# A change to a kernel

A Trainium2 kernel in raw Bass. Each change is traced through the code before it is run; then its result is given, and at the end why.

## The inputs

The reference program's inputs, by name, type and shape:

~~~text
L0_attn_x: float32 [2, 2048, 256]
L0_attn_Wq: float32 [256, 256]
L0_attn_Wk: float32 [256, 256]
L0_attn_Wv: float32 [256, 256]
L0_attn_Wu: float32 [256, 256]
L0_attn_Wo: float32 [256, 256]
L0_ffn_W_r: float32 [256, 256]
L0_ffn_W_k: float32 [256, 256]
L0_ffn_W_v: float32 [256, 256]
L0_ffn_mu_r: float32 [256]
L0_ffn_mu_k: float32 [256]
~~~

## The kernel

This version passes the check below. Parts that the changes do not touch are left out, as marked.

~~~python
from contextlib import ExitStack
import concourse.bass as bass
from concourse import mybir
F32 = mybir.dt.float32
F32R = mybir.dt.float32r
I32 = mybir.dt.int32
ALU = mybir.AluOpType
ACT = mybir.ActivationFunctionType
AX_X = mybir.AxisListType.X
P = 128
D = 256
HALVES = D // P
HEAD = 16
HEADS = D // HEAD
TILES = 4
BLOCK = TILES * P
ROW = TILES * D
BANK = 512
LN_EPS = 1e-5
NORM_EPS = 1e-12
RSQRT_MAGIC = 0x5F3759DF
STEP_SCALE = 0.375 ** 0.2
CUBIC_B = -2.2515998
CUBIC_C = 2.281366
HELD = 5
FFN_W = ("ffn_k", "ffn_r", "ffn_v")
ATT_W = ("k", "u", "q")
FFN = [(1, b) for b in range(8)] + [(2, b) for b in range(8)]
def macaron(nc, x, w_t, mu_r, mu_k, out):
    tokens = x.shape[0]
    batches, seq = 2, tokens // 2
    NB = tokens // BLOCK
    BB = seq // BLOCK
    assert x.shape[1] == D and NB == 8 and BB == 4
    with ExitStack() as ctx:
        def sb(name, shape, dt=F32):
            return ctx.enter_context(nc.sbuf_tensor(name, shape, dt))
        def sem(name):
            return ctx.enter_context(nc.semaphore(name))
# ... lines 40 to 42 left out
        raw_ffn = silu_u[:, 4 * ROW:4 * ROW + 2 * HALVES * D].rearrange("p (n c e) -> p n c e", n=2, c=HALVES)
        raw_att = q_store[:, 3 * ROW:3 * ROW + 3 * HALVES * D].rearrange("p (n c e) -> p n c e", n=3, c=HALVES)
        wv = sb("wv", [P, HALVES, D])
        ffn_hi = sb("ffn_hi", [P, 3, HALVES, D], F32R)
        ffn_lo = sb("ffn_lo", [P, 3, HALVES, D], F32R)
# ... lines 48 to 74 left out
        mix = sb("mix", [P, 2, HALVES, BLOCK])
        mix_k_hi = sb("mix_k_hi", [P, HALVES, BLOCK], F32R)
        mix_k_lo = sb("mix_k_lo", [P, HALVES, BLOCK], F32R)
        mix_r_hi = sb("mix_r_hi", [P, HALVES, BLOCK], F32R)
        mix_r_lo = sb("mix_r_lo", [P, HALVES, BLOCK], F32R)
        act_k = sb("act_k", [P, HALVES, BLOCK])
        act_hi = sb("act_hi", [P, HALVES, BLOCK], F32R)
        act_lo = sb("act_lo", [P, HALVES, BLOCK], F32R)
# ... lines 83 to 101 left out
        psK = ctx.enter_context(nc.psum_tensor("psK", [P, 2, BANK], F32))
        psRV = ctx.enter_context(nc.psum_tensor("psRV", [P, 2, BANK], F32))
        psA = ctx.enter_context(nc.psum_tensor("psA", [P, 2, BANK], F32))
        psX = ctx.enter_context(nc.psum_tensor("psX", [P, 2, BANK], F32))
        s_x0 = [sem(f"s_x0_{t}") for t in range(TILES)]
        s_x_in = [sem(f"s_x_in_{b}") for b in range(NB)]
        s_w_in = {name: sem(f"s_w_in_{name}") for name in (*FFN_W, *ATT_W, "v", "o")}
# ... lines 109 to 114 left out
        s_wmean = sem("s_wmean")
        s_wcen = sem("s_wcen")
        s_ffn_hi = sem("s_ffn_hi")
        s_ffn_lo = [sem(f"s_ffn_lo_{name}") for name in FFN_W]
# ... lines 119 to 128 left out
        s_mix = sem("s_mix")
        s_halo = sem("s_halo")
        s_hi_k = sem("s_hi_k")
        s_hi_r = sem("s_hi_r")
        s_lo_k = sem("s_lo_k")
        s_lo_r = sem("s_lo_r")
        s_k = sem("s_k")
        s_relu = sem("s_relu")
        s_act_hi = sem("s_act_hi")
        s_sq = sem("s_sq")
        s_act = sem("s_act")
        s_act_lo = sem("s_act_lo")
# ... lines 141 to 186 left out
        NEWTON_OPS = 8
        LAST = len(FFN) - 1
        PLAIN = 12
        def lows(n):
            return 2 * (n + 1) - 2 * (n >= PLAIN)
        def row(tile, block, start=0, n=ROW):
            return tile[:, block * ROW + start:block * ROW + start + n]
        def tile_row(tile, block, t):
            return row(tile, block, t * D, D)
        def q_half(a, m):
            return row(q_store, a % HELD, m * BLOCK, BLOCK)
        def added(n):
            stage, b = FFN[n]
            return (s_x1 if stage == 1 else s_x3), 2 * (b + 1)
        def mix_part(n, rk, h):
            return 4 * n + (2 * rk + h if n == 0 else 2 * h + rk) + 1
        xn_vector = {0: (0, 1, 2)}
        def normalized(n, t):
            vector = t in xn_vector.get(n, ())
            tiles = sorted((m, u) for m in range(n + 1) for u in range(TILES)
                           if (u in xn_vector.get(m, ())) == vector)
            return (s_xn0 if vector else s_xn), tiles.index((n, t)) + 1
        def prev_part(n, rk, h):
            return mix_part(n, rk, h) + n + 1
        def gate_of(n):
            if n > NB and n % 2:
                return k_tok[:].rearrange("p (g t) d -> p g (t d)", g=2)
            return gate[:]
        def last_of(t):
            return (psA, psK)[t % 2][:, t // 2, 0:D]
        def mean_of(name):
            bank, half = {"k": (0, 0), "u": (1, 0), "q": (1, 1), "v": (0, 1)}[name]
            return psX[:, bank, half * D:(half + 1) * D]
        def by_head(ap):
            return ap.rearrange("p (g e) -> p g e", e=HEAD)
        def norm_half(engine, g):
            tiles = by_head(gout[:, 2 * g:2 * g + 2, :].rearrange("p t d -> p (t d)"))
            n = heads // 2
            return engine.tensor_tensor(
                tiles, tiles, head_rn[:, g * n:(g + 1) * n].unsqueeze(2).to_broadcast([P, n, HEAD]), ALU.mult)
        block = ctx.enter_context(nc.Block())
        def raw_of(i):
            return raw_ffn_v[:] if FFN_W[i] == "ffn_v" else raw_ffn[:, i, :, :]
        def weight_rows(name):
            return w_t[name].rearrange("(c p) e -> p c e", p=P)
        @block.sync
        def _(sp):
            def load_x(b):
                sp.dma_start(row(xs, b).rearrange("p (t d) -> p t d", t=TILES),
                             x[b * BLOCK:(b + 1) * BLOCK, :].rearrange("(t p) d -> p t d", p=P)
                             ).then_inc(s_x_in[b], 16)
            def store_x(b):
                sp.wait_ge(s_x3, 2 * (b + 1))
                sp.dma_start(out[b * BLOCK:(b + 1) * BLOCK, :].rearrange("(t p) d -> p t d", p=P),
                             row(xs, b).rearrange("p (t d) -> p t d", t=TILES)).then_inc(s_out, 16)
            for t in (0, 1):
                sp.dma_start(tile_row(xs, 0, t), x[t * P:(t + 1) * P, :]).then_inc(s_x0[t], 16)
            sp.dma_start(raw_ffn[:, 0, :, :], weight_rows("ffn_k")).then_inc(s_w_in["ffn_k"], 16)
            sp.dma_start(raw_att[:, 0, :, :], weight_rows("k")).then_inc(s_w_in["k"], 16)
            load_x(1)
            sp.dma_start(raw_ffn[:, 1, :, :], weight_rows("ffn_r")).then_inc(s_w_in["ffn_r"], 16)
            sp.dma_start(raw_ffn_v[:], weight_rows("ffn_v")).then_inc(s_w_in["ffn_v"], 16)
            for n in (1, 2):
                sp.dma_start(raw_att[:, n, :, :], weight_rows(ATT_W[n])).then_inc(s_w_in[ATT_W[n]], 16)
            sp.dma_start(wv[:], weight_rows("v")).then_inc(s_w_in["v"], 16)
            load_x(2)
            sp.dma_start(wo[:], weight_rows("o")).then_inc(s_w_in["o"], 16)
            for b in range(3, NB):
                load_x(b)
            for b in range(NB - 1):
                store_x(b)
            for t in range(TILES):
                sp.wait_ge(s_x3_last, t + 1)
                sp.dma_start(out[(NB - 1) * BLOCK + t * P:(NB - 1) * BLOCK + (t + 1) * P, :],
                             tile_row(xs, NB - 1, t)).then_inc(s_out, 16)
            sp.wait_ge(s_out, 16 * (NB - 1 + TILES))
        @block.gpsimd
        def _(pool):
            nc.gpsimd.memset(ident[:], 0.0).then_inc(s_const, 1)
            nc.gpsimd.memset(head_mask[:], 1.0 / HEAD).then_inc(s_const, 1)
            nc.gpsimd.memset(minus_half[:], -0.5).then_inc(s_const, 1)
            nc.gpsimd.memset(mean_w[:], 1.0 / D).then_inc(s_const, 1)
            pool.wait_ge(s_const, 4)
            nc.gpsimd.affine_select(out=ident[:], in_=ident[:], compare_op=ALU.not_equal, fill=1.0, base=0,
                                    pattern=[[-1, P]], channel_multiplier=1).then_inc(s_const, 1)
            mask = by_head(head_mask[:])
            nc.gpsimd.affine_select(out=mask, in_=mask, compare_op=ALU.is_ge, fill=0.0, base=0,
                                    pattern=[[-HEAD, P // HEAD], [0, HEAD]],
                                    channel_multiplier=1).then_inc(s_const, 1)
            pool.wait_ge(s_const, 6)
            nc.gpsimd.affine_select(out=mask, in_=mask, compare_op=ALU.is_ge, fill=0.0, base=HEAD - 1,
                                    pattern=[[HEAD, P // HEAD], [0, HEAD]],
                                    channel_multiplier=-1).then_inc(s_const, 1)
            def scales_a(n):
                pool.wait_ge(s_aggA, 4 * (n + 1))
                nc.gpsimd.tensor_scalar(var_epsA[:], meanvarA[:, :, 1], 1.0, LN_EPS, ALU.mult, ALU.add
                                        ).then_inc(s_mvA, 1)
                if n > 0:
                    for t in range(TILES):
                        pool.wait_ge(*normalized(n - 1, t))
                pool.wait_ge(s_mvA, n + 1)
                nc.gpsimd.tensor_tensor(rstdA[:], var_epsA[:], minus_half[:], ALU.pow).then_inc(s_lnA, 1)
                pool.wait_ge(s_lnA, 3 * n + 1)
                nc.gpsimd.tensor_tensor(mean_rstdA[:], meanvarA[:, :, 0], rstdA[:], ALU.mult).then_inc(s_lnA, 1)
                pool.wait_ge(s_lnA, 3 * n + 2)
                nc.gpsimd.tensor_scalar(shiftA[:], mean_rstdA[:], -1.0, 0.0, ALU.mult, ALU.add).then_inc(s_lnA, 1)
            def scales_b(a):
                pool.wait_ge(s_aggB, 4 * (a + 1))
                nc.gpsimd.tensor_scalar(var_epsB[:, a, :], meanvarB[:, :, 1], 1.0, LN_EPS, ALU.mult, ALU.add
                                        ).then_inc(s_mvB, 1)
                pool.wait_ge(s_mvB, a + 1)
                nc.gpsimd.tensor_tensor(rstdB[:, a, :], var_epsB[:, a, :], minus_half[:], ALU.pow).then_inc(s_lnB, 1)
                pool.wait_ge(s_lnB, 2 * a + 1)
                nc.gpsimd.tensor_tensor(rstd2B[:, a, :], rstdB[:, a, :], rstdB[:, a, :],
                                        ALU.mult).then_inc(s_lnB, 1)
            def k_low(n):
                for h in range(HALVES):
                    pool.wait_ge(s_hi_k, 2 * n + h + 1)
                    nc.gpsimd.tensor_tensor(mix_k_lo[:, h, :], mix[:, 0, h, :], mix_k_hi[:, h, :].bitcast(F32),
                                            ALU.subtract).then_inc(s_lo_k, 1)
            def r_low(n):
                for h in range(HALVES):
                    pool.wait_ge(s_hi_r, 2 * n + h + 1)
                    nc.gpsimd.tensor_tensor(mix_r_lo[:, h, :], mix[:, 1, h, :], mix_r_hi[:, h, :].bitcast(F32),
                                            ALU.subtract).then_inc(s_lo_r, 1)
            def act_squares(n):
                for h in range(HALVES):
                    pool.wait_ge(s_act_hi, 2 * n + h + 1)
                    nc.gpsimd.tensor_tensor(act_k[:, h, :], act_k[:, h, :], act_k[:, h, :],
                                            ALU.mult).then_inc(s_sq, 1)
            def act_low(n, squares=True):
                if squares:
                    act_squares(n)
                for h in range(HALVES):
                    pool.wait_ge(s_sq, 2 * n + h + 1)
                    nc.gpsimd.tensor_tensor(act_lo[:, h, :], act_k[:, h, :], act_hi[:, h, :].bitcast(F32),
                                            ALU.subtract).then_inc(s_act_lo, 1)
            def weights_low(which):
                for i in which:
                    pool.wait_ge(s_att_hi, i + 1)
                    nc.gpsimd.tensor_tensor(att_lo[:, :, i, :], raw_att[:, i, :, :],
                                            att_hi[:, :, i, :].bitcast(F32),
                                            ALU.subtract).then_inc(s_att_lo, 1)
            def x1_low(a):
                for g in range(2):
                    pool.wait_ge(s_x1hi, a)
                    nc.gpsimd.tensor_tensor(x1_lo[:, g * BANK:(g + 1) * BANK], row(xs, a, g * BANK, BANK),
                                            x1_hi[:, g * BANK:(g + 1) * BANK].bitcast(F32),
                                            ALU.subtract).then_inc(s_x1lo, 1)
            def kt_low(a):
                for g in range(2):
                    pool.wait_ge(s_kt_hi, 2 * (a - 1) + g + 1)
                    tiles = slice(2 * g, 2 * g + 2)
                    nc.gpsimd.tensor_tensor(k_lo[:, tiles, :], k_tok[:, tiles, :], k_hi[:, tiles, :].bitcast(F32),
                                            ALU.subtract).then_inc(s_kt_lo, 1)
            def norm_second(j):
                pool.wait_ge(s_rn, j + 1)
                pool.wait_ge(s_gu, 2 * j + 2)
                norm_half(nc.gpsimd, 1).then_inc(s_gn1, 1)
            def act_low2(n):
                for h in range(HALVES):
                    pool.wait_ge(s_act, 2 * (n - NB) + h + 1)
                    nc.gpsimd.tensor_tensor(act_lo[:, h, :], act_k[:, h, :], act_hi[:, h, :].bitcast(F32),
                                            ALU.subtract).then_inc(s_act_lo, 1)
            def add_ffn2(n):
                b = FFN[n][1]
                for g in range(2):
                    pool.wait_ge(s_gated, 2 * n + g + 1)
                    xb = row(xs, b, g * BANK, BANK)
                    nc.gpsimd.tensor_tensor(xb, xb, gate_of(n)[:, g, :], ALU.add).then_inc(s_x3, 1)
            scales_a(0)
            pool.wait_ge(s_ffn_hi, 1)
            pool.wait_ge(*normalized(0, 2))
            nc.gpsimd.tensor_tensor(ffn_lo[:, 0, :, :], raw_of(0), ffn_hi[:, 0, :, :].bitcast(F32),
                                    ALU.subtract).then_inc(s_ffn_lo[0], 1)
            scales_a(1)
            r_low(0)
            act_squares(0)
            scales_a(2)
            k_low(1)
            weights_low((0, 1, 2))
            scales_b(0)
            for i in range(1, 6):
                act_low(i)
                k_low(i + 1)
                if i > 1:
                    kt_low(i - 1)
                scales_a(i + 2)
                scales_b(i)
                x1_low(i)
                if i == 2:
                    pool.wait_ge(s_wo_hi, 1)
                    nc.gpsimd.tensor_tensor(wo_lo[:], wo[:], wo_hi[:].bitcast(F32), ALU.subtract).then_inc(s_wo_lo, 1)
            norm_second(0)
            act_low(6)
            k_low(7)
            kt_low(5)
# ... lines 384 to 415 left out
            k_low(15)
            pool.wait_ge(s_lo_r, 2 * len(FFN))
            add_ffn2(14)
        @block.scalar
        def _(act):
            for t in (2, 3):
                act.dma_start(tile_row(xs, 0, t), x[t * P:(t + 1) * P, :]).then_inc(s_x0[t], 16)
            for rk, given in enumerate((mu_k, mu_r)):
                act.dma_start(mu_rows[rk:rk + 1, :], given.rearrange("p h -> (p h)").unsqueeze(0)).then_inc(s_mu_in, 16)
            def ffn_weight_high(i):
                act.wait_ge(s_w_in[FFN_W[i]], 16)
                nc.scalar.activation(ffn_hi[:, i, :, :], raw_of(i), ACT.Identity).then_inc(s_ffn_hi, 1)
            def att_weight_high(i):
                act.wait_ge(s_wcen, i + 1)
                nc.scalar.activation(att_hi[:, :, i, :], raw_att[:, i, :, :],
                                     ACT.Identity).then_inc(s_att_hi, 1)
            def normalize(n, tiles=range(TILES)):
                b = FFN[n][1]
                act.wait_ge(s_lnA, 3 * (n + 1))
                if n > 0:
                    act.wait_ge(s_tA, 2 * n)
                for t in tiles:
                    if t in xn_vector.get(n, ()):
                        continue
                    nc.scalar.activation(xn[:, t, :], tile_row(xs, b, t), ACT.Identity,
                                         bias=shiftA[:, t:t + 1], scale=rstdA[:, t:t + 1]).then_inc(s_xn, 1)
            def first_column(n):
                stage, b = FFN[n]
                act.wait_ge(s_halo, n + 1)
                nc.scalar.activation(mix[:, :, :, 0], halo[:, 0 if b % BB == 0 else stage, :, :],
                                     ACT.Copy).then_inc(s_prev, 1)
            def previous_part(n, rk, h):
                act.wait_ge(s_tA, 2 * n + h + 1)
                nc.scalar.activation(mix[:, rk, h, 1:BLOCK], psA[:, h, 0:BLOCK - 1], ACT.Copy,
                                     scale=one_mu[:, rk, h:h + 1]).then_inc(s_prev, 1)
            def previous(n, halves=range(HALVES)):
                act.wait_ge(s_lo_k, 2 * n)
                act.wait_ge(s_lo_r, 2 * n)
                if 0 in halves:
                    first_column(n)
                for h in halves:
                    for rk in range(2):
                        previous_part(n, rk, h)
            def mix_high(n, rk, halves=range(HALVES)):
                hi, done, used = ((mix_k_hi, s_hi_k, s_k), (mix_r_hi, s_hi_r, s_r))[rk]
                if n > 0:
                    act.wait_ge(used, 2 * n)
                for h in halves:
                    act.wait_ge(s_mix, mix_part(n, rk, h))
                    nc.scalar.activation(hi[:, h, :], mix[:, rk, h, :], ACT.Identity).then_inc(done, 1)
            def activate_k(n, halves=range(HALVES)):
                for h in halves:
                    act.wait_ge(s_k, 2 * n + h + 1)
                    if n > 0 and h == 0:
                        act.wait_ge(s_act_lo, 2 * n)
                    nc.scalar.activation(act_k[:, h, :], psK[:, h, :], ACT.Relu).then_inc(s_relu, 1)
                    if n > 0 and h == 0:
                        act.wait_ge(s_v, 2 * n)
                    act.wait_ge(s_relu, 2 * n + h + 1)
                    nc.scalar.activation(act_hi[:, h, :], act_k[:, h, :], ACT.Square).then_inc(s_act_hi, 1)
            def activate_k2(n):
                for h in range(HALVES):
                    act.wait_ge(s_k, 2 * n + h + 1)
                    if h == 0:
                        act.wait_ge(s_act_lo, lows(n - 1))
                        act.wait_ge(s_v, 2 * n)
                    nc.scalar.activation(act_k[:, h, :], psK[:, h, :], ACT.Relu).then_inc(s_relu, 1)
                    act.wait_ge(s_relu, 2 * n + h + 1)
                    if n != PLAIN:
                        nc.scalar.activation(act_hi[:, h, :], act_k[:, h, :], ACT.Square).then_inc(s_act_hi, 1)
                        if n < PLAIN:
                            act.wait_ge(s_act_hi, lows(n - 1) + h + 1)
                    if n <= PLAIN:
                        nc.scalar.activation(act_k[:, h, :], act_k[:, h, :], ACT.Square).then_inc(s_act, 1)
            def sigmoid_r(n, g):
                act.wait_ge(s_r, 2 * n + g + 1)
                if n > 0 and g == 0 and n != NB + 1:
                    act.wait_ge(*added(n - 2 if n > NB else n - 1))
                nc.scalar.activation(gate_of(n)[:, g, :], psRV[:, g, :], ACT.Sigmoid).then_inc(s_gate, 1)
            def x2_high(a):
                for h in range(HALVES):
                    act.wait_ge(s_tB, 2 * a + h + 1)
                    if a > 0 and h == 0:
                        act.wait_ge(s_q, 2 * a)
                    nc.scalar.activation(x2_hi[:, h, :], psX[:, h, :], ACT.Identity).then_inc(s_x2hi, 1)
            def x1_high(a):
                act.wait_ge(s_x1, 2 * (a + 1))
                act.wait_ge(s_gt, a)
                nc.scalar.activation(x1_hi[:], row(xs, a), ACT.Identity).then_inc(s_x1hi, 1)
            def kt_high(a, g):
                act.wait_ge(s_kt, 4 * a + 2 * g + 2)
                tiles = slice(2 * g, 2 * g + 2)
                nc.scalar.activation(k_hi[:, tiles, :], k_tok[:, tiles, :], ACT.Identity).then_inc(s_kt_hi, 1)
# ... lines 509 to 523 left out
            def relu_q(a):
                for m in range(HALVES):
                    act.wait_ge(s_q, 2 * a + m + 1)
                    nc.scalar.activation(q_half(a, m), psX[:, m, :], ACT.Relu).then_inc(s_relu_q, 1)
            def square_heads(j):
                ps = psA if j < BB else psK
                for g in range(2):
                    act.wait_ge(s_o, 2 * j + g + 1)
                    if j > 0 and g == 0:
                        act.wait_ge(s_ss, 2 * j)
                    nc.scalar.activation(squares[:, g, :], ps[:, g, :], ACT.Square,
                                         scale=float(HEAD) ** -0.5).then_inc(s_squares, 1)
            def keep_g_rows(j):
                for h in range(HALVES):
                    act.wait_ge(s_tg, 2 * j + h + 1)
                    if j > 0 and h == 0:
                        act.wait_ge(s_wo, 2 * j)
                    nc.scalar.activation(g_hi[:, h, :], psX[:, h, :], ACT.Identity).then_inc(s_g, 1)
            act.wait_ge(s_zero, 1)
            nc.scalar.activation(warm[:], warm[:], ACT.Sigmoid)
            ffn_weight_high(0)
            normalize(0)
            first_column(0)
            act.wait_ge(s_one_mu, 1)
            for h in range(HALVES):
                previous_part(0, 0, h)
            for h in range(HALVES):
                mix_high(0, 0, (h,))
                previous_part(0, 1, h)
            ffn_weight_high(1)
            ffn_weight_high(2)
            activate_k(0, (0,))
            mix_high(0, 1)
            normalize(1)
            activate_k(0, (1,))
            previous(1)
            sigmoid_r(0, 0)
            sigmoid_r(0, 1)
            mix_high(1, 0)
            att_weight_high(0)
            mix_high(1, 1)
            normalize(2)
            att_weight_high(1)
            att_weight_high(2)
            def front(i, nxt, a):
                activate_k(i)
                if a is not None:
                    x2_high(a)
                if nxt is not None:
                    previous(nxt)
                sigmoid_r(i, 0)
                if nxt is not None:
                    mix_high(nxt, 0)
            for i in range(1, 7):
                front(i, i + 1, i - 1)
# ... lines 579 to 595 left out
                if i == 2:
                    act.wait_ge(s_w_in["o"], 16)
                    nc.scalar.activation(wo_hi[:], wo[:], ACT.Identity).then_inc(s_wo_hi, 1)
                relu_q(i - 1)
# ... lines 600 to 657 left out
            previous(15, (0,))
            sigmoid_r(14, 0)
            previous(15, (1,))
            sigmoid_r(14, 1)
            mix_high(15, 0)
            mix_high(15, 1)
            activate_k2(15)
            sigmoid_r(15, 0)
            sigmoid_r(15, 1)
        @block.vector
        def _(dve):
            nc.vector.memset(warm[:], 0.0).then_inc(s_zero, 1)
            nc.vector.memset(halo[:], 0.0).then_inc(s_halo, 1)
            def ffn_weight_low(i):
                dve.wait_ge(s_ffn_hi, i + 1)
                nc.vector.tensor_tensor(ffn_lo[:, i, :, :], raw_of(i), ffn_hi[:, i, :, :].bitcast(F32),
                                        ALU.subtract).then_inc(s_ffn_lo[i], 1)
            def center_weight(name, means):
                dve.wait_ge(s_wmean, means)
                w = wv[:] if name == "v" else raw_att[:, ATT_W.index(name)]
                nc.vector.tensor_tensor(w, w, mean_of(name).unsqueeze(1).to_broadcast([P, HALVES, D]),
                                        ALU.subtract).then_inc(s_wcen, 1)
            def bn_rows(n, tiles):
                stage, b = FFN[n]
                if n > 0 and 0 in tiles:
                    dve.wait_ge(s_aggA, 4 * n)
                if stage == 2:
                    dve.wait_ge(s_x2, 2 * (b + 1))
                elif b > 0:
                    dve.wait_ge(s_x_in[b], 16)
                for t in tiles:
                    if n == 0:
                        dve.wait_ge(s_x0[t], 16)
                    nc.vector.bn_stats(statsA[:, t, :], tile_row(xs, b, t)).then_inc(s_bnA, 1)
            def bn_all(n):
                if n > 0:
                    dve.wait_ge(s_lnA, 3 * n)
                for t in range(TILES):
                    dve.wait_ge(s_bnA, 4 * n + t + 1)
                    nc.vector.bn_aggr(meanvarA[:, t, :], statsA[:, t, :]).then_inc(s_aggA, 1)
            def stats_a(n):
                bn_rows(n, range(TILES))
                bn_all(n)
            def stats_b(a):
                dve.wait_ge(s_x1, 2 * (a + 1))
                if a > 0:
                    dve.wait_ge(s_mvB, a)
                for t in range(TILES):
                    nc.vector.bn_stats(statsB[:, t, :], tile_row(xs, a, t)).then_inc(s_bnB, 1)
                for t in range(TILES):
                    dve.wait_ge(s_bnB, 4 * a + t + 1)
                    nc.vector.bn_aggr(meanvarB[:, t, :], statsB[:, t, :]).then_inc(s_aggB, 1)
            def mix_one(n, rk, h):
                dve.wait_ge(s_prev, prev_part(n, rk if n == 0 else 1, h))
                m = mix[:, rk, h, :]
                nc.vector.scalar_tensor_tensor(out=m, in0=psA[:, h, :], scalar=mu[:, rk, h:h + 1], in1=m,
                                               op0=ALU.mult, op1=ALU.add).then_inc(s_mix, 1)
            def next_column(n):
                nc.vector.tensor_tensor(halo[:, FFN[n][0], :, :], one_mu[:],
                                        psA[:, :, BLOCK - 1].unsqueeze(1).to_broadcast([P, 2, HALVES]),
                                        ALU.mult).then_inc(s_halo, 1)
            def mix_current(n, halves=range(HALVES)):
                for h in halves:
                    for rk in range(2):
                        mix_one(n, rk, h)
                if HALVES - 1 in halves:
                    next_column(n)
            def r_low(n):
                for h in range(HALVES):
                    dve.wait_ge(s_hi_r, 2 * n + h + 1)
                    nc.vector.tensor_tensor(mix_r_lo[:, h, :], mix[:, 1, h, :], mix_r_hi[:, h, :].bitcast(F32),
                                            ALU.subtract).then_inc(s_lo_r, 1)
            def act_low2(n):
                for h in range(HALVES):
                    dve.wait_ge(s_act_hi, lows(n - 1) + h + 1)
                    nc.vector.scalar_tensor_tensor(out=psK[:, h, :], in0=psK[:, h, :], scalar=0.0, in1=act_k[:, h, :],
                                                   op0=ALU.max, op1=ALU.mult).then_inc(s_act, 1)
                    dve.wait_ge(s_act, 2 * (n - NB) + h + 1)
                    nc.vector.tensor_tensor(act_lo[:, h, :], psK[:, h, :], act_hi[:, h, :].bitcast(F32),
                                            ALU.subtract).then_inc(s_act_lo, 1)
            def gate_ffn(n, g):
                dve.wait_ge(s_v, 2 * n + g + 1)
                nc.vector.scalar_tensor_tensor(out=gate_of(n)[:, g, :], in0=psRV[:, g, :], scalar=0.5, in1=gate_of(n)[:, g, :],
                                               op0=ALU.mult, op1=ALU.mult).then_inc(s_gated, 1)
            def add_ffn1(n, g):
                b = FFN[n][1]
                dve.wait_ge(s_gated, 2 * n + g + 1)
                xb = row(xs, b, g * BANK, BANK)
                nc.vector.tensor_tensor(xb, xb, gate_of(n)[:, g, :], ALU.add).then_inc(s_x1, 1)
            def x2_low(a):
                for h in range(HALVES):
                    dve.wait_ge(s_x2hi, 2 * a + h + 1)
                    nc.vector.tensor_tensor(x2_lo[:, h, :], psX[:, h, :], x2_hi[:, h, :].bitcast(F32),
                                            ALU.subtract).then_inc(s_x2lo, 1)
            def silu(a, t):
                dve.wait_ge(s_sig, 4 * a + t + 1)
                su = tile_row(silu_u, a % HELD, t)
                nc.vector.scalar_tensor_tensor(out=su, in0=(psX, psK)[t // 2][:, t % 2, D:2 * D],
                                               scalar=rstdB[:, a, t:t + 1], in1=su, op0=ALU.mult,
                                               op1=ALU.mult).then_inc(s_silu, 1)
            def g_low(j):
                for h in range(HALVES):
                    dve.wait_ge(s_g, 2 * j + h + 1)
                    nc.vector.tensor_tensor(g_lo[:, h, :], psX[:, h, :], g_hi[:, h, :].bitcast(F32),
                                            ALU.subtract).then_inc(s_g_lo, 1)
            def keep_g(a):
                dve.wait_ge(s_gt, a + 1)
# ... lines 765 to 772 left out
            def mask_kv(batch):
                dve.wait_ge(s_kv, batch + 1)
                nc.vector.tensor_tensor(kv_bd[:, batch, :, :],
                                        (psA, psRV)[batch][:, 1, 0:D].rearrange("p (h e) -> p h e", h=HALVES),
                                        head_mask[:].unsqueeze(1).to_broadcast([P, HALVES, P]),
                                        ALU.mult).then_inc(s_kvbd, 1)
            def gate_heads(j):
                ps = psA if j < BB else psK
                for g in range(2):
                    dve.wait_ge(s_squares, 2 * j + g + 1)
                    if j > 0 and g == 0:
                        dve.wait_ge(s_tg, 2 * j)
                    nc.vector.tensor_tensor(gout[:, 2 * g:2 * g + 2, :].rearrange("p t d -> p (t d)"), ps[:, g, :],
                                            row(silu_u, j % HELD, g * BANK, BANK), ALU.mult).then_inc(s_gu, 1)
# ... lines 787 to 793 left out
                def then(ins):
                    step[0] += 1
                    ins.then_inc(s_newton, 1)
                    dve.wait_ge(s_newton, j * NEWTON_OPS + step[0])
# ... lines 798 to 819 left out
            def add_attention(j):
                for g in range(2):
                    dve.wait_ge(s_wo, 2 * j + g + 1)
                    xb = row(xs, j, g * BANK, BANK)
                    nc.vector.tensor_tensor(xb, xb, psX[:, g, :], ALU.add).then_inc(s_x2, 1)
            def finish_last():
                for t in range(TILES):
# ... lines 827 to 833 left out
                    nc.vector.tensor_tensor(xb, xb, gated, ALU.add).then_inc(s_x3_last, 1)
            def normalize_some(n):
                dve.wait_ge(s_lnA, 3 * n + 1)
                if n > 0:
                    dve.wait_ge(s_tA, 2 * n)
                for t in xn_vector[n]:
                    nc.vector.tensor_scalar(xn[:, t, :], tile_row(xs, FFN[n][1], t), meanvarA[:, t, 0:1],
                                            rstdA[:, t:t + 1], ALU.subtract, ALU.mult).then_inc(s_xn0, 1)
            stats_a(0)
            normalize_some(0)
            dve.wait_ge(s_mu_t, 1)
            nc.vector.tensor_copy(mu[:].rearrange("p r h -> p h r"),
                                  psK[:, 0, 0:2 * HALVES].rearrange("p (h r) -> p h r", r=2)).then_inc(s_mu, 1)
            dve.wait_ge(s_mu, 1)
            nc.vector.tensor_scalar(one_mu[:], mu[:], -1.0, 1.0, ALU.mult, ALU.add).then_inc(s_one_mu, 1)
            for h in range(HALVES):
                mix_one(0, 0, h)
            for h in range(HALVES):
                dve.wait_ge(s_hi_k, h + 1)
                nc.vector.tensor_tensor(mix_k_lo[:, h, :], mix[:, 0, h, :], mix_k_hi[:, h, :].bitcast(F32),
                                        ALU.subtract).then_inc(s_lo_k, 1)
                bn_rows(1, ((0,), (1, 2, 3))[h])
            bn_all(1)
            for h in range(HALVES):
                mix_one(0, 1, h)
            next_column(0)
            ffn_weight_low(1)
            center_weight("k", 1)
            stats_a(2)
            ffn_weight_low(2)
            def act_low_first(h):
                dve.wait_ge(s_sq, h + 1)
                nc.vector.tensor_tensor(act_lo[:, h, :], act_k[:, h, :], act_hi[:, h, :].bitcast(F32),
                                        ALU.subtract).then_inc(s_act_lo, 1)
            act_low_first(0)
            act_low_first(1)
            mix_current(1)
            center_weight("u", 3)
            center_weight("q", 3)
            center_weight("v", 4)
            gate_ffn(0, 0)
            add_ffn1(0, 0)
            r_low(1)
            gate_ffn(0, 1)
            add_ffn1(0, 1)
            stats_b(0)
            def projections(a):
                for t in range(TILES):
                    silu(a, t)
            for i in range(1, 7):
                if 1 < i <= 5:
                    stats_a(i + 2)
                x2_low(i - 1)
                mix_current(i + 1)
                if i == 1:
                    stats_a(3)
                projections(i - 1)
                if i == 6:
# ... lines 892 to 965 left out
            for g in range(2):
                dve.wait_ge(s_gate, 2 * LAST + g + 1)
            finish_last()
        @block.tensor
        def _(pe):
            def product(dst, a_hi, a_lo, b_hi, b_lo, start, stop):
                nc.tensor.matmul(dst, a_hi, b_hi, start=start, stop=False)
                nc.tensor.matmul(dst, a_hi, b_lo, start=False, stop=False)
                return nc.tensor.matmul(dst, a_lo, b_hi, start=False, stop=stop)
            def tok(t):
                return slice(t * P, (t + 1) * P)
            def transpose_a(n, free=()):
                if n > 0:
                    pe.wait_ge(s_halo, n + 1)
                for s, v in free:
                    pe.wait_ge(s, v)
                for h in range(HALVES):
                    for t in range(TILES):
                        if h == 0:
                            pe.wait_ge(*normalized(n, t))
                        last = nc.tensor.transpose(psA[:, h, tok(t)], xn[:, t, h * P:(h + 1) * P], ident[:])
                    last.then_inc(s_tA, 1)
            def ffn_k(n, free=()):
                for s, v in free:
                    pe.wait_ge(s, v)
                def part(m, c):
                    if m == 0:
                        pe.wait_ge(s_hi_k, 2 * n + c + 1)
                        pe.wait_ge(s_lo_k, 2 * n + c + 1)
                    last = product(psK[:, m, :], ffn_hi[:, 0, c, tok(m)], ffn_lo[:, 0, c, tok(m)],
                                   mix_k_hi[:, c, :], mix_k_lo[:, c, :], c == 0, c == HALVES - 1)
                    if c == HALVES - 1:
                        last.then_inc(s_k, 1)
                if n in (0, 14, LAST):
                    for c in range(HALVES):
                        for m in range(HALVES):
                            part(m, c)
                else:
                    for m in range(HALVES):
                        for c in range(HALVES):
                            part(m, c)
            def ffn_r(n):
                pe.wait_ge(s_hi_r, 2 * n + 2)
                pe.wait_ge(s_lo_r, 2 * n + 2)
                if n > 0:
                    pe.wait_ge(s_gated, 2 * n)
                for t in range(TILES):
                    for c in range(HALVES):
                        last = product(psRV[:, t // 2, (t % 2) * D:(t % 2 + 1) * D], mix_r_hi[:, c, tok(t)],
                                       mix_r_lo[:, c, tok(t)], ffn_hi[:, 1, c, :], ffn_lo[:, 1, c, :],
                                       c == 0, c == HALVES - 1)
                    if t % 2:
                        last.then_inc(s_r, 1)
            def ffn_v(n):
                if n == LAST:
                    pe.wait_ge(s_halo, n + 2)
                for t in range(TILES):
                    dst = psRV[:, t // 2, (t % 2) * D:(t % 2 + 1) * D]
                    if n == LAST:
                        dst = last_of(t)
                    elif t % 2 == 0:
                        pe.wait_ge(s_gate, 2 * n + t // 2 + 1)
                    for c in range(HALVES):
                        if t == 0:
                            if n == PLAIN:
                                pe.wait_ge(s_act, 2 * (n - NB) + c + 1)
                            else:
                                pe.wait_ge(s_act_lo, lows(n - 1) + c + 1)
                        if n == PLAIN:
                            last = nc.tensor.matmul(dst, act_k[:, c, tok(t)], raw_ffn_v[:, c, :],
                                                    start=(c == 0), stop=(c == HALVES - 1))
                            continue
                        last = product(dst, act_hi[:, c, tok(t)], act_lo[:, c, tok(t)], ffn_hi[:, 2, c, :],
                                       ffn_lo[:, 2, c, :], c == 0, c == HALVES - 1)
                    if n == LAST:
                        last.then_inc(s_f_last, 1)
                    elif t % 2:
                        last.then_inc(s_v, 1)
            def transpose_b(a):
                for h in range(HALVES):
                    if a > 0:
                        pe.wait_ge(s_relu_q, 2 * a - 1 + h)
                    for t in range(TILES):
                        if h == 0 and t % 2 == 0:
                            pe.wait_ge(s_x1, 2 * a + t // 2 + 1)
                        last = nc.tensor.transpose(psX[:, h, tok(t)], row(xs, a, t * D + h * P, P), ident[:])
                    last.then_inc(s_tB, 1)
# ... lines 1053 to 1086 left out
            def kv(batch, free):
                for s, v in free:
                    pe.wait_ge(s, v)
                pe.wait_ge(s_gacc, BB * (batch + 1))
                for h in range(HALVES):
                    for c in range(HALVES):
                        last = nc.tensor.matmul((psA, psRV)[batch][:, 1, h * P:(h + 1) * P], g_acc[:, c, h * P:(h + 1) * P],
                                                wv[:, c, h * P:(h + 1) * P], start=(c == 0), stop=(c == HALVES - 1))
                last.then_inc(s_kv, 1)
            def q_of(a, freed):
                s, v = freed
                for m in range(HALVES):
                    pe.wait_ge(s, v - 1 + m)
                    for c in range(HALVES):
                        last = product(psX[:, m, :], att_hi[:, c, 2, tok(m)], att_lo[:, c, 2, tok(m)],
                                       x2_hi[:, c, :], x2_lo[:, c, :], c == 0, c == HALVES - 1)
                    last.then_inc(s_q, 1)
# ... lines 1104 to 1126 left out
            def project_out(j):
                pe.wait_ge(s_wo_lo, 1)
                pe.wait_ge(s_g_lo, 2 * j + 2)
                for t in range(TILES):
                    dst = psX[:, t // 2, (t % 2) * D:(t % 2 + 1) * D]
                    for c in range(HALVES):
                        last = product(dst, g_hi[:, c, tok(t)], g_lo[:, c, tok(t)], wo_hi[:, c, :],
                                       wo_lo[:, c, :], c == 0, c == HALVES - 1)
                    if t % 2:
                        last.then_inc(s_wo, 1)
            def weight_mean(name):
                pe.wait_ge(s_w_in[name], 16)
                if name == "v":
                    pe.wait_ge(s_wcen, 1)
                w = wv[:] if name == "v" else raw_att[:, ATT_W.index(name)]
                for c in range(HALVES):
                    last = nc.tensor.matmul(mean_of(name), mean_w[:], w[:, c, :],
                                            start=(c == 0), stop=(c == HALVES - 1))
                last.then_inc(s_wmean, 1)
            def keep_clock_up(n):
                for _ in range(n):
                    nc.tensor.transpose(psRV[:, 0, 0:P], ident[:], ident[:])
            pe.wait_ge(s_const, 7)
            keep_clock_up(26)
            pe.wait_ge(s_mu_in, 32)
            for h in range(HALVES):
                last = nc.tensor.transpose(psK[:, 0, 2 * h:2 * h + 2],
                                           mu_rows[:].rearrange("r (p h) -> r h p", h=HALVES)[:, h, :], ident[0:2, 0:2])
            last.then_inc(s_mu_t, 1)
            transpose_a(0)
            keep_clock_up(4)
            weight_mean("k")
            pe.wait_ge(s_ffn_lo[0], 1)
            ffn_k(0)
            weight_mean("u")
            weight_mean("q")
            transpose_a(1)
            pe.wait_ge(s_ffn_lo[1], 1)
            ffn_r(0)
            weight_mean("v")
            pe.wait_ge(s_ffn_lo[2], 1)
            ffn_v(0)
            ffn_k(1, [(s_relu, 2)])
            transpose_a(2)
            pe.wait_ge(s_wcen, 4)
            transpose_b(0)
            ffn_r(1)
            pe.wait_ge(s_att_lo, 3)
            k_and_u(0)
            ffn_v(1)
            gram(0)
            q_of(0, (s_silu, 2))
            for i in range(2, 5):
                ffn_k(i, [(s_gacc, i - 1)])
                transpose_a(i + 1)
                transpose_b(i - 1)
# ... lines 1183 to 1255 left out
_W = {"ffn_k": "L0_ffn_W_k", "ffn_r": "L0_ffn_W_r", "ffn_v": "L0_ffn_W_v", "k": "L0_attn_Wk",
      "v": "L0_attn_Wv", "u": "L0_attn_Wu", "q": "L0_attn_Wq", "o": "L0_attn_Wo"}
def kernel(**inputs):
# ... lines 1259 to 1268 left out
    def dram(name):
        return nc.dram_tensor(name, arrays[name].shape, F32, kind="ExternalInput").ap()
    out = nc.dram_tensor("out_dram", arrays["x_dram"].shape, F32, kind="ExternalOutput").ap()
# ... lines 1272 to 1276 left out
~~~

## The check

Each version is built for the chip and then run in the instruction-level simulator with its race detector on. The run must end, and the outputs must be finite and agree with the reference within bounds. A version can fail by a data race, a semaphore race, a deadlock, NaN or inf, wrong values, a read of memory that it has not written, or a refusal by the build. The simulator fills memory that was never written with NaN and refuses most reads of bytes that still belong to an earlier tile. The race detector takes semaphore waits and drains, with what follows from them, as order. Queue order serves between TensorE's matmuls and transposes, except in the row-tile case below; on another engine it does not order a compute instruction's write after an earlier compute instruction's read, whatever the distance. It also counts as data races, when nothing orders them, two engines on one PSUM bank and 32-partition quadrant, reads included; two matmuls from different row tiles of one tiling mode into one bank and quadrant; and two Pool instructions in which different Q7 cores both read or both write the same 16 partitions, the cores being counted from each operand's start partition. A wait on an engine's compute instruction covers its earlier compute instructions. Most reads of SBUF or PSUM bytes last written under another tensor's name are refused, padding included.

## Change 1, to the kernel above

~~~diff
--- before.py
+++ after.py
@@ -200,12 +200,15 @@
             return (s_x1 if stage == 1 else s_x3), 2 * (b + 1)
         def mix_part(n, rk, h):
             return 4 * n + (2 * rk + h if n == 0 else 2 * h + rk) + 1
-        xn_vector = {0: (0, 1, 2)}
+        xn_vector = {0: (0, 1, 2), 1: (0, 1, 2, 3)}
         def normalized(n, t):
             vector = t in xn_vector.get(n, ())
             tiles = sorted((m, u) for m in range(n + 1) for u in range(TILES)
                            if (u in xn_vector.get(m, ())) == vector)
             return (s_xn0 if vector else s_xn), tiles.index((n, t)) + 1
+        def k_parts(n):
+            return 2 * (n - 1)
+        HIGH_ORDER = (1, 2, 0)
         def prev_part(n, rk, h):
             return mix_part(n, rk, h) + n + 1
         def gate_of(n):
@@ -242,12 +245,12 @@
             for t in (0, 1):
                 sp.dma_start(tile_row(xs, 0, t), x[t * P:(t + 1) * P, :]).then_inc(s_x0[t], 16)
             sp.dma_start(raw_ffn[:, 0, :, :], weight_rows("ffn_k")).then_inc(s_w_in["ffn_k"], 16)
+            load_x(1)
             sp.dma_start(raw_att[:, 0, :, :], weight_rows("k")).then_inc(s_w_in["k"], 16)
-            load_x(1)
             sp.dma_start(raw_ffn[:, 1, :, :], weight_rows("ffn_r")).then_inc(s_w_in["ffn_r"], 16)
+            sp.dma_start(raw_att[:, 1, :, :], weight_rows("u")).then_inc(s_w_in["u"], 16)
             sp.dma_start(raw_ffn_v[:], weight_rows("ffn_v")).then_inc(s_w_in["ffn_v"], 16)
-            for n in (1, 2):
-                sp.dma_start(raw_att[:, n, :, :], weight_rows(ATT_W[n])).then_inc(s_w_in[ATT_W[n]], 16)
+            sp.dma_start(raw_att[:, 2, :, :], weight_rows("q")).then_inc(s_w_in["q"], 16)
             sp.dma_start(wv[:], weight_rows("v")).then_inc(s_w_in["v"], 16)
             load_x(2)
             sp.dma_start(wo[:], weight_rows("o")).then_inc(s_w_in["o"], 16)
@@ -301,7 +304,7 @@
                                         ALU.mult).then_inc(s_lnB, 1)
             def k_low(n):
                 for h in range(HALVES):
-                    pool.wait_ge(s_hi_k, 2 * n + h + 1)
+                    pool.wait_ge(s_hi_k, k_parts(n) + h + 1)
                     nc.gpsimd.tensor_tensor(mix_k_lo[:, h, :], mix[:, 0, h, :], mix_k_hi[:, h, :].bitcast(F32),
                                             ALU.subtract).then_inc(s_lo_k, 1)
             def r_low(n):
@@ -355,16 +358,15 @@
                     xb = row(xs, b, g * BANK, BANK)
                     nc.gpsimd.tensor_tensor(xb, xb, gate_of(n)[:, g, :], ALU.add).then_inc(s_x3, 1)
             scales_a(0)
+            scales_a(1)
             pool.wait_ge(s_ffn_hi, 1)
-            pool.wait_ge(*normalized(0, 2))
-            nc.gpsimd.tensor_tensor(ffn_lo[:, 0, :, :], raw_of(0), ffn_hi[:, 0, :, :].bitcast(F32),
-                                    ALU.subtract).then_inc(s_ffn_lo[0], 1)
-            scales_a(1)
-            r_low(0)
+            nc.gpsimd.tensor_tensor(ffn_lo[:, 1, :, :], raw_of(1), ffn_hi[:, 1, :, :].bitcast(F32),
+                                    ALU.subtract).then_inc(s_ffn_lo[1], 1)
             act_squares(0)
             scales_a(2)
+            weights_low((0,))
             k_low(1)
-            weights_low((0, 1, 2))
+            weights_low((1, 2))
             scales_b(0)
             for i in range(1, 6):
                 act_low(i)
@@ -449,7 +451,10 @@
                 nc.scalar.activation(mix[:, rk, h, 1:BLOCK], psA[:, h, 0:BLOCK - 1], ACT.Copy,
                                      scale=one_mu[:, rk, h:h + 1]).then_inc(s_prev, 1)
             def previous(n, halves=range(HALVES)):
-                act.wait_ge(s_lo_k, 2 * n)
+                if n == 1:
+                    act.wait_ge(s_k, 2)
+                else:
+                    act.wait_ge(s_lo_k, k_parts(n))
                 act.wait_ge(s_lo_r, 2 * n)
                 if 0 in halves:
                     first_column(n)
@@ -541,29 +546,27 @@
                     nc.scalar.activation(g_hi[:, h, :], psX[:, h, :], ACT.Identity).then_inc(s_g, 1)
             act.wait_ge(s_zero, 1)
             nc.scalar.activation(warm[:], warm[:], ACT.Sigmoid)
-            ffn_weight_high(0)
             normalize(0)
             first_column(0)
             act.wait_ge(s_one_mu, 1)
             for h in range(HALVES):
                 previous_part(0, 0, h)
+            ffn_weight_high(1)
             for h in range(HALVES):
-                mix_high(0, 0, (h,))
+                act.wait_ge(s_mix, mix_part(0, 0, h))
                 previous_part(0, 1, h)
-            ffn_weight_high(1)
+            mix_high(0, 1)
+            activate_k(0)
             ffn_weight_high(2)
-            activate_k(0, (0,))
-            mix_high(0, 1)
-            normalize(1)
-            activate_k(0, (1,))
+            sigmoid_r(0, 0)
+            att_weight_high(0)
+            sigmoid_r(0, 1)
             previous(1)
-            sigmoid_r(0, 0)
-            sigmoid_r(0, 1)
+            ffn_weight_high(0)
             mix_high(1, 0)
-            att_weight_high(0)
+            att_weight_high(1)
             mix_high(1, 1)
             normalize(2)
-            att_weight_high(1)
             att_weight_high(2)
             def front(i, nxt, a):
                 activate_k(i)
@@ -669,7 +672,7 @@
             nc.vector.memset(warm[:], 0.0).then_inc(s_zero, 1)
             nc.vector.memset(halo[:], 0.0).then_inc(s_halo, 1)
             def ffn_weight_low(i):
-                dve.wait_ge(s_ffn_hi, i + 1)
+                dve.wait_ge(s_ffn_hi, HIGH_ORDER.index(i) + 1)
                 nc.vector.tensor_tensor(ffn_lo[:, i, :, :], raw_of(i), ffn_hi[:, i, :, :].bitcast(F32),
                                         ALU.subtract).then_inc(s_ffn_lo[i], 1)
             def center_weight(name, means):
@@ -840,42 +843,38 @@
                     nc.vector.tensor_scalar(xn[:, t, :], tile_row(xs, FFN[n][1], t), meanvarA[:, t, 0:1],
                                             rstdA[:, t:t + 1], ALU.subtract, ALU.mult).then_inc(s_xn0, 1)
             stats_a(0)
-            normalize_some(0)
             dve.wait_ge(s_mu_t, 1)
             nc.vector.tensor_copy(mu[:].rearrange("p r h -> p h r"),
                                   psK[:, 0, 0:2 * HALVES].rearrange("p (h r) -> p h r", r=2)).then_inc(s_mu, 1)
             dve.wait_ge(s_mu, 1)
             nc.vector.tensor_scalar(one_mu[:], mu[:], -1.0, 1.0, ALU.mult, ALU.add).then_inc(s_one_mu, 1)
-            for h in range(HALVES):
-                mix_one(0, 0, h)
-            for h in range(HALVES):
-                dve.wait_ge(s_hi_k, h + 1)
-                nc.vector.tensor_tensor(mix_k_lo[:, h, :], mix[:, 0, h, :], mix_k_hi[:, h, :].bitcast(F32),
-                                        ALU.subtract).then_inc(s_lo_k, 1)
-                bn_rows(1, ((0,), (1, 2, 3))[h])
-            bn_all(1)
-            for h in range(HALVES):
-                mix_one(0, 1, h)
+            normalize_some(0)
+            stats_a(1)
+            for rk in range(2):
+                for h in range(HALVES):
+                    mix_one(0, rk, h)
             next_column(0)
-            ffn_weight_low(1)
-            center_weight("k", 1)
-            stats_a(2)
-            ffn_weight_low(2)
+            r_low(0)
+            normalize_some(1)
             def act_low_first(h):
                 dve.wait_ge(s_sq, h + 1)
                 nc.vector.tensor_tensor(act_lo[:, h, :], act_k[:, h, :], act_hi[:, h, :].bitcast(F32),
                                         ALU.subtract).then_inc(s_act_lo, 1)
+            center_weight("k", 1)
+            ffn_weight_low(2)
             act_low_first(0)
             act_low_first(1)
+            stats_a(2)
+            center_weight("u", 2)
             mix_current(1)
-            center_weight("u", 3)
+            ffn_weight_low(0)
             center_weight("q", 3)
-            center_weight("v", 4)
             gate_ffn(0, 0)
             add_ffn1(0, 0)
-            r_low(1)
             gate_ffn(0, 1)
             add_ffn1(0, 1)
+            center_weight("v", 4)
+            r_low(1)
             stats_b(0)
             def projections(a):
                 for t in range(TILES):
@@ -990,13 +989,22 @@
                     pe.wait_ge(s, v)
                 def part(m, c):
                     if m == 0:
-                        pe.wait_ge(s_hi_k, 2 * n + c + 1)
-                        pe.wait_ge(s_lo_k, 2 * n + c + 1)
+                        pe.wait_ge(s_hi_k, k_parts(n) + c + 1)
+                        pe.wait_ge(s_lo_k, k_parts(n) + c + 1)
                     last = product(psK[:, m, :], ffn_hi[:, 0, c, tok(m)], ffn_lo[:, 0, c, tok(m)],
                                    mix_k_hi[:, c, :], mix_k_lo[:, c, :], c == 0, c == HALVES - 1)
                     if c == HALVES - 1:
                         last.then_inc(s_k, 1)
-                if n in (0, 14, LAST):
+                if n == 0:
+                    pe.wait_ge(s_w_in["ffn_k"], 16)
+                    for m in range(HALVES):
+                        for c in range(HALVES):
+                            if m == 0:
+                                pe.wait_ge(s_mix, mix_part(0, 0, c))
+                            last = nc.tensor.matmul(psK[:, m, :], raw_ffn[:, 0, c, tok(m)], mix[:, 0, c, :],
+                                                    start=(c == 0), stop=(c == HALVES - 1))
+                        last.then_inc(s_k, 1)
+                elif n in (14, LAST):
                     for c in range(HALVES):
                         for m in range(HALVES):
                             part(m, c)
@@ -1147,25 +1155,25 @@
                 for _ in range(n):
                     nc.tensor.transpose(psRV[:, 0, 0:P], ident[:], ident[:])
             pe.wait_ge(s_const, 7)
-            keep_clock_up(26)
+            keep_clock_up(24)
             pe.wait_ge(s_mu_in, 32)
             for h in range(HALVES):
                 last = nc.tensor.transpose(psK[:, 0, 2 * h:2 * h + 2],
                                            mu_rows[:].rearrange("r (p h) -> r h p", h=HALVES)[:, h, :], ident[0:2, 0:2])
             last.then_inc(s_mu_t, 1)
+            keep_clock_up(6)
             transpose_a(0)
-            keep_clock_up(4)
             weight_mean("k")
-            pe.wait_ge(s_ffn_lo[0], 1)
             ffn_k(0)
             weight_mean("u")
-            weight_mean("q")
-            transpose_a(1)
             pe.wait_ge(s_ffn_lo[1], 1)
             ffn_r(0)
-            weight_mean("v")
+            transpose_a(1)
+            weight_mean("q")
             pe.wait_ge(s_ffn_lo[2], 1)
             ffn_v(0)
+            weight_mean("v")
+            pe.wait_ge(s_ffn_lo[0], 1)
             ffn_k(1, [(s_relu, 2)])
             transpose_a(2)
             pe.wait_ge(s_wcen, 4)
~~~

### Trace

1. Hunks in order.
- `xn_vector` gains `1: (0, 1, 2, 3)`; `k_parts(n) = 2*(n-1)` and `HIGH_ORDER` are added (s_xn, s_xn0, s_hi_k, s_lo_k, s_ffn_hi counts).
- SP: load order of x(1), k, u and ffn_v is changed.
- Pool: `k_low` uses `k_parts`; `scales_a(1)` moves up; Pool now makes ffn_lo[1], not ffn_lo[0]; `r_low(0)` leaves; `weights_low` is split.
- ACT: `previous(1)` waits s_k 2; the opening is reordered; `mix_high(0, 0)` and `normalize(1)` go; the weight highs run 1, 2, 0.
- DVE: `ffn_weight_low` uses `HIGH_ORDER`; the opening is reordered; `r_low(0)` and `normalize_some(1)` are new; `center_weight("u", 3)` becomes `("u", 2)`.
- PE: `ffn_k(0)` becomes plain fp32 matmuls from raw_ffn and mix into psK; weight means, `transpose_a(1)` and clock transposes move.

2. Normalization counts. s_xn: ACT `normalize(0)` does t=3 only, value 1; `normalize(2)` gives 2 to 5. `normalized(2, t)` indexes the non-vector tiles (0,3),(2,0).. and gives t+2. s_xn0: (0,0..2) give 1 to 3 and (1,0..3) give 4 to 7, in the order DVE issues them. A middle trip, n=5, has s_xn index 1+4*3+t+1 = t+14, matching the increments. The counts agree.

3. Does `bn_all(1)` overwrite meanvarA while `normalize_some(0)` still reads it, now that they are close on DVE? Before each bn_aggr stands `dve.wait_ge(s_bnA, 4 * n + t + 1)`, with value 5 for t=0. That is a bn_stats issued after `normalize_some(0)`, and a wait on it covers the earlier reads. The same holds for `normalize_some(1)` against `stats_a(2)` with value 9. rstdA: `scales_a(1)` waits s_xn0 1..3 and s_xn 1 before pow; `scales_a(2)` waits s_xn0 4..7. `normalize_some(1)` waits s_lnA 4, which also follows s_aggA 8 through Pool, so meanvarA is complete; its s_tA 2 wait frees xn. Ordered.

4. First mix. ACT s_prev: first_column 1, parts (0,0,0) and (0,0,1) give 2 and 3, then (0,1,h) give 4 and 5. `mix_one(0, rk, h)` waits 2, 3, 4, 5. Can ACT and DVE meet in a psA bank? ACT rereads bank h only after `act.wait_ge(s_mix, mix_part(0, 0, h))`, h+1, and DVE returns to bank h only at s_prev 4+h. `next_column(0)` follows the s_prev 5 wait. Nothing meets there.

5. `ffn_k(0)`: operands are fp32 raw_ffn (s_w_in["ffn_k"] 16) and mix[:, 0, c] (s_mix c+1). psK bank 0 was read by DVE's mu copy; DVE waits s_mu before `mix_one`, so s_mix 1 puts that read first. s_k reaches 2. `previous(1)` overwrites mix[:,0] after s_k 2 and mix[:,1] after s_lo_r 2, from DVE `r_low(0)`, which itself waited s_hi_r. All readers are covered.

6. High and low counts. s_hi_k and s_lo_k now start at block 1: `k_low(1)` waits 1, 2; `ffn_k(1)` waits 1, 2; `k_low(7)` waits 13, 14; block 15 waits 29, 30. Printed users all go through `k_parts`. s_ffn_hi: weight 1 gives 1, weight 2 gives 2, weight 0 gives 3; Pool waits 1 for `raw_of(1)`, DVE 2 for weight 2 and 3 for weight 0. PE waits s_ffn_lo[1], [2], [0] before `ffn_r(0)`, `ffn_v(0)`, `ffn_k(1)`. Consistent.

7. Could the new order deadlock? PE's mu transposes precede `transpose_a(0)`, so DVE's s_mu_t wait before `normalize_some(0)` is met. `scales_a(1)` needs DVE `stats_a(1)`, which needs only x(1) and s_lnA 3. ACT reaches `sigmoid_r(0, 0)` after weight highs 1 and 2; `ffn_r(0)` needs Pool's ffn_lo[1] and DVE's `r_low(0)`, both upstream. `previous(1)` needs s_tA 3, 4; `transpose_a(1)` needs s_halo 2 and s_xn0 7, both before. `mix_one(1, ..)` waits s_prev 8 and 10 against ACT totals 8 and 10. Pool's `weights_low((0,))` needs s_att_hi 1, from s_wcen 1; `k_low(1)` then needs s_hi_k from `mix_high(1, 0)`, which needs mix_current(1). No cycle appears.

8. Weight means share psX: `{"k": (0, 0), "u": (1, 0), "q": (1, 1), "v": (0, 1)}`. Bank 0 holds k and v; bank 1 holds u and q. For bank 0, `weight_mean("v")` waits `pe.wait_ge(s_wcen, 1)`, so the DVE read for k is over. For bank 1, is the DVE read for u apart from the PE write for q? `center_weight("u", 2)` waits s_wmean 2, which is k and u only. PE then goes on: `ffn_r(0)`, `transpose_a(1)`, `weight_mean("q")`, whose only wait is `pe.wait_ge(s_w_in[name], 16)`, a DMA that SP issues without waiting for DVE.

9. Does some other chain order that pair? Read before write: after center u DVE raises s_wcen to 2, but PE waits s_wcen 4 only before `transpose_b(0)`. `transpose_a(1)` waits s_xn0 7 and s_halo 2, both raised before center u. So nothing holds PE back.
Write before read: DVE's waits between `normalize_some(1)` and center u are s_wmean 1, s_ffn_hi 2, s_sq 1 and 2, s_aggA 8, x_in[2], s_lnA 6, s_bnA 9..12, then s_wmean 2. s_sq comes from `act_squares(0)` behind `ffn_k(0)`; s_ffn_hi 2 is ACT after `activate_k(0)`; the rest are DVE, Pool or DMA. None follows `weight_mean("q")`, and x(2) being queued after q's load orders no PE instruction. The first version's value 3 covered q's matmuls.

10. Consequence: the VectorE subtract reads psX[:, 1, 0:256] on all partitions while the two matmuls may write psX[:, 1, 256:512]. The Trainium skill's PSUM page says that disjoint columns of one bank and quadrant still collide when TensorE writes and VectorE reads, and that bank and quadrant, not address, must be guarded. The pair is unordered, so the conflict exists whatever the timing of a run.

11. Remaining places: `center_weight("q", 3)` and `("v", 4)` read after their writers, and PE next touches psX in `transpose_b(0)` after s_wcen 4. raw_ffn's later reuse as silu_u slot 4 lies in sigmoid_u, which is left out; Pool's read of weight 1 and DVE's of weight 0 precede `ffn_r(0)` and `ffn_k(1)`, and ACT waits on their s_r and s_k early.

12. Weighing: counts, buffers and wait cycles hold. The single fault is the u read against the q write in psX bank 1, unordered in both directions. Values would stay right in a lucky order, but the detector should report a PSUM bank conflict before any comparison.

Verdict before the run: it fails with a data race (chance of passing: 4 in 100).

### Result

The version failed with a data race.

~~~text
PsumBankConflict: PSUM bank conflict (core 0): DVE READ(psX) and the earlier PE WRITE(psX) both use PSUM bank 7, partitions 0-31, and nothing orders them: the earlier instruction is PE instruction #82 and engine DVE is only synchronized with PE instructions through #48.
Prior Instruction I-2870 :  PE Matmult out=[dt.float32@psX_set+768:[[1024, 128], [1, 256]]] in=[dt.float32@q_store_set+4352:[[5120, 128], [1, 256]], dt.float32@mean_w_set:[[128, 128], [1, 128]]] start_tensor_calc=False stop_tensor_calc=True tile_size=(128, 128) tile_position=(0, 0)  update:S[s_wmean]++1
Current Instruction I-1740 : DVE TensorTensor wait:S[s_wmean]>=2 out=[dt.float32@q_store_set+3584:[[5120, 128], [1, 512]]] in=[dt.float32@q_store_set+3584:[[5120, 128], [1, 512]], dt.float32@psX_set+512:[[1024, 128], [0, 2], [1, 256]]] op=AluOpType.subtract  update:S[s_wcen]++1
~~~

## Trying a fix

Step 8 found this fault. The VectorE read at psX_set+512 is `center_weight("u", 2)`, waiting s_wmean 2; PE #82 at +768 is `weight_mean("q")`'s closing matmul, in bank 7. The read must follow s_wmean 3. Raising that count is chosen because it leaves PE unheld.

~~~diff
--- before.py
+++ after.py
@@ -866,5 +866,5 @@
             act_low_first(1)
             stats_a(2)
-            center_weight("u", 2)
+            center_weight("u", 3)
             mix_current(1)
             ffn_weight_low(0)
~~~

Value 3 puts both q matmuls before VectorE reads u's mean, and PE next writes that bank after s_wcen 4. The new risk is a cycle: `weight_mean("q")` stands behind `ffn_r(0)` and `transpose_a(1)`, whose needs, s_lo_r 2, s_halo 2 and s_xn0 7, are all raised before the u subtract, and behind a free DMA. Bank 0 keeps its s_wcen 1 guard. What remains is a fault in left-out lines that this one hid. Chance of passing: 90 in 100.

The patched version passed the check.

The run confirms that value 3 removes the conflict and adds no deadlock; the patched version was not run on a chip. The patch cures the fault, giving up the u subtract's early start: it and `mix_current(1)` behind it now wait for PE's `weight_mean("q")` too. The forecast's "whose needs, s_lo_r 2, s_halo 2 and s_xn0 7" is incomplete: `ffn_r(0)` also waits s_hi_r 2 and follows s_ffn_lo[1], neither needing the u subtract. Its "The read must follow s_wmean 3" is too strict: either order of the pair would do, so a wait for s_wcen 2 before `weight_mean("q")` would also order it.

## Why change 1 failed

The rule that decides the case, from the Trainium skill's PSUM page, is that TensorE and VectorE must be ordered per PSUM bank and 32-partition quadrant.

A chip is at risk too: the page reports PSUM_COLLISION and mostly wrong data in colliding reads when the accesses overlap. That was not run.

The trace in hindsight. Steps 8 to 10 decided it. Steps 8 and 10 hold, and so does the conclusion of step 9.

Step 7 is false in "which needs only x(1) and s_lnA 3": `stats_a(1)` also waits s_aggA 4 and s_bnA 5 to 8, DVE's own earlier increments, so no cycle follows. Step 9 is false in "the rest are DVE, Pool or DMA": s_wmean 1 and 2 come from PE, from the k and u means, both ahead of q, so its conclusion stands.

Step 11 rested partly on the left-out sigmoid_u for the reuse of raw_ffn. The failing run stopped at its first error and said nothing on that doubt; the patched version passed, so the check found no second fault behind it.

To carry over. When a wait count on matmul results is lowered or the matmuls are reordered, list every TensorE write into the same PSUM bank and 32-partition quadrant, other columns included, and find the wait or chain of waits that orders each against the reader, in either direction.
